# A change to a kernel

A Trainium2 kernel in Tile. Each change is traced through the code before it is run; then its result is given, and at the end why.

## The inputs

The reference program's inputs, by name, type and shape:

~~~text
x: float32 [625, 512]
src: int32 [20625]
dst: int32 [20625]
edge_type_4: int32 [20625]
edge_weight: float32 [20625]
L0_gnn_W_self: float32 [512, 512]
L0_gnn_b_self: float32 [512]
L0_gnn_W_rel: float32 [4, 512, 512]
L0_gnn_b_rel: float32 [4, 512]
L0_gnn_ln1_g: float32 [512]
L0_gnn_ln1_b: float32 [512]
L0_gnn_ln2_g: float32 [512]
L0_gnn_ln2_b: float32 [512]
L0_gnn_W_ffn1: float32 [512, 1024]
L0_gnn_b_ffn1: float32 [1024]
L0_gnn_W_ffn2: float32 [1024, 512]
L0_gnn_b_ffn2: float32 [512]
~~~

## The kernel

This version passes the check below. Parts that the changes do not touch are left out, as marked.

~~~python
from contextlib import ExitStack
import math
import concourse.bass as bass
import concourse.tile as tile
from concourse import mybir
from concourse.masks import make_identity
from concourse._compat import with_exitstack
F32 = mybir.dt.float32
F32R = mybir.dt.float32r
I32 = mybir.dt.int32
BF16 = mybir.dt.bfloat16
AF = mybir.ActivationFunctionType
# ... lines 13 to 16 left out
class EdgePlan:
    def __init__(self, n_nodes, n_tiles, n_free, nb):
# ... lines 19 to 28 left out
        self.inner = [b for b in range(nb) if b not in self.dense]
        self.order = [*self.dense, *self.inner]
        self.each = -(-n_nodes // nb)
        assert self.each < P
        self.first = [b * self.each for b in range(nb)]
        self.size = [min(self.each, n_nodes - n) for n in self.first]
        b0, b1 = self.inner[0], self.inner[-1]
# ... lines 36 to 41 left out
        for k in range(self.groups):
            unit = list(range(self.group0 + EG * k, self.group0 + EG * (k + 1)))
            lo, hi = self.row(window[unit[0]][0]), self.row(window[unit[-1]][1] - 1)
            bs = tuple(b for b in range(lo // P, hi // P + 1) if b in self.inner)
            if len(bs) == 1:
                limits = (bs[0] * P if bs[0] > b0 else 0, (bs[0] + 1) * P if bs[0] < b1 else nb * P)
            else:
                limits = (bs[0] * P + P // 2, bs[1] * P + P // 2)
                assert len(bs) == 2 and limits[0] <= lo and hi < limits[1]
# ... lines 51 to 54 left out
class Plan:
# ... lines 56 to 60 left out
    def op(self, engine, us, fn, after=(), take=(), give=(), lag=0.08, rank=None, order=False, level=None):
        o = Plan.Op()
        o.engine, o.us, o.fn, o.take, o.give, o.lag, o.rank, o.level = engine, us, fn, list(take), list(give), lag, rank, level
        if engine == "PE":
            o.lag = max(lag, Plan.BEHIND)
        o.after = [(a, a.us if order and a.engine == engine else a.us + (0.0 if a.engine == engine == "PE" else a.lag))
# ... lines 67 to 72 left out
    def emit(self):
        for o in reversed(self.ops):
            o.tail = o.us + o.lag + max((b.tail for b in o.nexts), default=0.0)
        order = self.times()
        for o in order:
            if o.fn:
                o.fn()
    def times(self):
        left, order, t = list(self.ops), [], 0.0
        free, buffers, back = {"POOL": 3.0}, dict(self.buffers), []
        ranks = {o: o.rank if o.rank else (4, -o.tail) for o in left}
        key = lambda o: (*(ranks[o] if o.level is None else (o.level, *ranks[o][1:])), o.n)
        while left:
# ... lines 86 to 89 left out
            for o in left:
                if free.get(o.engine, 0.0) > t + 1e-6 or any(buffers[k] < o.take.count(k) for k in o.take):
# ... lines 92 to 96 left out
            for o in can.values():
                if any(buffers[k] < o.take.count(k) for k in o.take):
                    continue
                o.at = t
                for k in o.take:
# ... lines 102 to 105 left out
                order.append(o)
# ... lines 107 to 111 left out
        return order
@with_exitstack
def gnn_layer(ctx, tc, x, edges, edge_groups, firsts, fourths, windows, w_self, w_rel, w_ffn1, w_ffn2, brel_in, rows_in, bf1_in, out, n_edges):
    nc = tc.nc
    N, D = out.shape
    R = w_rel.shape[0]
    F = w_ffn1.shape[1]
    NT = edges.shape[2]
    NB = -(-N // P)
# ... lines 121 to 124 left out
    ep = EdgePlan(N, NT, n_edges - N, NB)
    NG = ep.each
    NC = R * NB
    HOTS = 4
    OUTER = ep.dense
    inner = ep.inner
    B0 = inner[0]
    at_of = {b: n for n, b in enumerate(ep.order)}
    ND = len(OUTER)
    SL = windows.shape[1] // 4
    PE, DVE, ACT = mybir.EngineType.PE, mybir.EngineType.DVE, mybir.EngineType.Activation
    const = ctx.enter_context(tc.tile_pool(name="const", bufs=1))
# ... lines 137 to 165 left out
        nc.sync.dma_start(to, bass.AP(tensor=rows_in.tensor, offset=rows_in.offset + n0,
                                      ap=[[0, P], [1, n1 - n0]]))
# ... lines 168 to 201 left out
    GROUP0, GROUPS = ep.group0, ep.groups
    INNER = len(inner)
# ... lines 204 to 226 left out
    def node_constants():
# ... lines 228 to 231 left out
        for b in range(NB):
            n = ep.size[b]
            nc.vector.tensor_scalar(node_f[:n, at_of[b]:at_of[b] + 1], place[:n], float(ep.first[b]), None, op0=ALU.add)
            if b in inner:
# ... lines 236 to 284 left out
    KEPT = 9
# ... lines 286 to 324 left out
    limits = ep.limits
# ... lines 326 to 357 left out
    before = early.tile([P, 4, NB], F32, name="before")
# ... lines 359 to 367 left out
    def rows_of(table_, at, to, b0=0, b1=NB):
# ... lines 369 to 466 left out
    def group_columns():
# ... lines 468 to 471 left out
        nc.vector.scalar_tensor_tensor(inside, d, float((inner[-1] + 1) * P), wgt_g, op0=ALU.is_lt, op1=ALU.mult)
# ... lines 473 to 477 left out
    QT = 4
    UNIT = SL // 4
# ... lines 480 to 486 left out
    def slot_hots(d, u):
        of = turned_fields[d][:, :, u * UNIT:(u + 1) * UNIT]
        nb_, np_ = UNIT // TB, UNIT // TP
# ... lines 490 to 502 left out
    def slot_sums(d, u, q, low, high, place):
        if (d, u, q) == (d, 0, 0):
            sums_w[OUTER[d]] = const.tile([P, NC, P], F32, tag="sums_w", name=f"sums_w{d}", bufs=2)
# ... lines 506 to 508 left out
        for i in range(QT):
            t = q * QT + i
# ... lines 511 to 513 left out
    def empty_sums(d, u, q, p):
        n0 = 2 * (u * UNIT + q * QT)
        nc.vector.tensor_reduce(
            sums_w[OUTER[d]][:NG + 1, :, n0:n0 + 2 * QT].rearrange("p c (t h) -> p t h c", h=2),
            p[:NG + 1, :QT * 3 * 2 * NC].rearrange("p (t a h c) -> p t h c a", t=QT, a=3, h=2),
# ... lines 519 to 534 left out
    def first_norm(zi, name, got, pool_pow=False):
# ... lines 536 to 540 left out
        def centred():
            got["a"] = edge.tile([P, D], F32, tag="ow", name=f"za_{name}", bufs=OW)
            nc.vector.scalar_tensor_tensor(got["a"], zi, got["mean"], g1_bc, op0=ALU.subtract, op1=ALU.mult)
        def scaled():
            got["x1"] = edge.tile([P, D], F32, tag="ow", name=f"x1_{name}", bufs=OW)
            nc.vector.scalar_tensor_tensor(got["x1"], got["a"], got["t"][:, 1:2], b1_bc, op0=ALU.mult, op1=ALU.add)
        def bias():
# ... lines 548 to 550 left out
        return [("st", "DVE", 0.68, stats_, []), ("mean", "DVE", 0.36, mean_, ["st"])] + rs + [
            ("a", "DVE", 0.70, centred, ["mean"]), ("x1", "DVE", 0.72, scaled, ["a", "r3"]),
            ("bias", "DVE", 0.66, bias, ["x1"])]
# ... lines 554 to 562 left out
    def feed_forward(x1T_b, box, members, name, halves=False):
        cuts = (0, 3 * D // 4, D)
        nn = members[-1][0].stop
        pus = {}
        def up(f):
            pu = pus[f] = ps.tile([P, D], F32, tag="ps", name=f"pu_{name}_{f}")
            for k in range(KD):
                nc.tensor.matmul(pu[:, :nn], w1_sb[:, k, f * P:(f + 1) * P], x1T_b()[:, k, :nn],
                                 start=(k == 0), stop=(k == KD - 1))
        def act(f):
            nc.scalar.activation(box["gT"][:, f, :nn], pus[f][:, :nn], AF.Gelu, bias=bf1[:, f:f + 1])
        def down(i):
            at, zi, xi, store = members[i]
            n = at.stop - at.start
            cols = [slice(*c) for c in zip(cuts, cuts[1:])] if halves else [slice(0, D)]
            po, got = {}, {}
            def part(h, f0, f1):
                c = cols[h]
                w = c.stop - c.start
                if f0 == 0:
                    po[h] = ps.tile([P, D], F32, tag="ps", name=f"po_{name}_{i}_{h}")
                for f in range(f0, f1):
                    nc.tensor.matmul(po[h][:n, :w], box["gT"][:, f, at], w2_sb[:, f, c],
                                     start=(f == 0), stop=(f == KF - 1))
            def summed(h):
                c = cols[h]
                if h == 0:
                    got["y"] = edge.tile([P, D], F32, tag="ow", name=f"y_{name}_{i}", bufs=OW)
                    got["st"] = work.tile([P, 2, 6], F32, tag="bn", name=f"st_y{name}_{i}", bufs=HOTS)
                nc.vector.tensor_add(got["y"][:n, c], po[h][:n, :c.stop - c.start], zi[:n, c])
            def stats_(h):
                nc.vector.bn_stats(got["st"][:n, h, :], got["y"][:n, cols[h]])
            def mean_():
                got["mean"], got["t"] = aggregate(got["st"][:n, :len(cols), :], f"y{name}_{i}")
            def centred():
                got["a"] = edge.tile([P, D], F32, tag="ow", name=f"ya_{name}_{i}", bufs=OW)
                nc.vector.scalar_tensor_tensor(got["a"][:n], got["y"][:n], got["mean"], g2_bc[:n],
                                               op0=ALU.subtract, op1=ALU.mult)
            def scaled():
                for c in (slice(0, 5 * D // 8), slice(5 * D // 8, D)) if halves else cols:
                    nc.vector.scalar_tensor_tensor(got["y"][:n, c], got["a"][:n, c], got["t"][:, 1:2], xi[:n, c],
                                                   op0=ALU.mult, op1=ALU.add)
                    store(got["y"], c)
            n_f = 4 if halves else 2
            parts = [(h, f, f + n_f, n_f * 0.87 * (cols[h].stop - cols[h].start) / D, lambda h=h, f=f: part(h, f, f + n_f))
                     for h in range(len(cols)) for f in range(0, KF, n_f)]
            norm = []
            for h in range(len(cols)):
                w = (cols[h].stop - cols[h].start) / D
                norm.append((f"y{h}", "DVE", 0.66 * w, lambda h=h: summed(h),
                             [f"po{h}", "z"] + ([f"y{h - 1}"] if h else [])))
                norm.append((f"st{h}", "DVE", 0.70 * w, lambda h=h: stats_(h), [f"y{h}"]))
            norm.append(("mean", "DVE", 0.36, mean_, [f"st{h}" for h in range(len(cols))]))
            norm += [] if halves else rsqrt_steps(got, "mean")
            norm.append(("a", "DVE", 0.70, centred, ["mean"]))
            norm += root_steps(got, "mean") if halves else []
            norm.append(("scaled", "DVE", 0.72, scaled, ["a", "r3", "x"]))
            norm.append(("stored", "SP", 0.0, None, ["scaled"]))
            return parts, norm
        return [(lambda f=f: up(f), lambda f=f: act(f)) for f in range(KF)], [down(i) for i in range(len(members))]
    def store_block(b, o, c):
        n, at = ep.size[b], ep.first[b]
        whole = n if n == P else n // 16 * 16
        nc.sync.dma_start(out[at:at + whole, c], o[:whole, c])
        if whole < n:
            nc.scalar.dma_start(out[at + whole:at + n, c], o[whole:n, c])
    MS = 8
    WARM = 8
    ES = 6
    LAND = 3.0
    OHS = 3
    OW = 5
    GT = 2
    GATHER = 1.3
    SLACK = 1.2
    PAUSE = 200
    RUN = 4
    LATER = 0.3
    PARTED = 1, 2
    LA = 3
# ... lines 643 to 650 stand in the diff
        stats = x_stats(0)
        def next_norm(i):
            nonlocal stats
            if i < NB:
                pre_norm(i, stats)
            if i + 1 < NB:
                stats = x_stats(i + 1)
        warm = ps_one.tile([P, D], F32, tag="one", name="warm")
        for _ in range(WARM):
            nc.tensor.matmul(warm, zeros[:, :P], zeros, start=True, stop=True)
        next_norm(0)
        for k, n in ((0, 1), (1, 1), (2, 2)):
            transposed(hT[0][:, k:k + n, :], z[:, 0, k * P:(k + n) * P], f"h0_{k}")
        next_norm(1)
        hots, waiting, later, sums_now = {}, units[:EARLY], [], []
        for r in range(R):
            for i in range(NB):
                def next_transposed():
                    transposed(hT[i + 1], z[:, i + 1, :], f"h{i + 1}")
                    next_norm(i + 2 if i == 0 else i + 3)
                table_rows(r, i, next_transposed if r == 0 and i + 1 < NB else None)
                for d, u, q in sums_now:
                    p = slot_sums(d, u, q, *hots[d, u], ((ps_one, "one"), (ps_acc, "acc"), (ps_add, "add"), (ps_add, "add"))[q % 4])
                    empty_sums(d, u, q, p)
                sums_now = [later.pop(0) for _ in range(min(PER_ROW, len(later)))]
                if r == 0 and i < 3:
                    if i == 0:
                        next_norm(3)
                        find_tiles()
                    rows_of_tiles(2 * i, min(2 * i + 2, NB))
                if (r, i) == (0, 3):
                    find_windows()
                if (r, i) == (1, 0):
                    edge_columns()
                if (r, i) == (1, 1):
                    slot_weights(0, ND)
                    slot_fields()
                if (r, i) == (1, 4):
                    slot_weights(ND, NB)
                    slot_degrees()
                    degrees_turned = relation_degrees()
                if (r, i) == (2, 2):
                    degrees_turned()
                if (r, i) >= (1, 3) and waiting and len(later) + len(sums_now) <= PER_ROW:
                    d, u = waiting.pop(0)
                    if d not in turned_fields:
                        turn_fields(d)
                    hots[d, u] = slot_hots(d, u)
                    later += [(d, u, q) for q in range(UNIT // QT)]
                if (r, i) == (1, NB - 1):
                    group_columns()
                if r == 3 and i < KD:
                    nc.vector.tensor_add(ws_sb[:, i, i * P:(i + 1) * P], ws_sb[:, i, i * P:(i + 1) * P], ident)
                if (r, i) == (3, 0):
                    for g_bc in (g1_bc, g2_bc):
                        nc.vector.tensor_scalar(g_bc, g_bc, 1.0 / RS, None, op0=ALU.mult)
                if (r, i) == FIRST_AT:
                    first_edges()
                    load_first_edges()
                if (r, i) == (2, NB - 1):
                    set_limits(0)
                    set_limits(1)
                    total_outside = count_outside()
            later_loads(r)
        for d, u, q in sums_now + later:
            p = slot_sums(d, u, q, *hots[d, u], ((ps_one, "one"), (ps_acc, "acc"), (ps_add, "add"), (ps_add, "add"))[q % 4])
            empty_sums(d, u, q, p)
        for d in range(ND):
            if d not in turned_fields:
                turn_fields(d)
# ... lines 721 to 727 stand in the diff
    at_ = {}
    first_ready = op("DVE", 2.4, first_columns, rank=(0.3,), level=6)
    def read_outside():
        at_["outside"] = nc.values_load(n_out[0:1, 0:1], min_val=0, max_val=8 * P * NT)
    own = {}
    for n, b in enumerate(ep.order):
        first, second, added = self_part(b)
        rank = (2, 0.1 * n) if n < len(OUTER) else (5, n)
        s = op("PE", 1.735, first, take=["ps"], rank=rank)
        s = op("PE", 1.735, second, after=[s], give=["T"], lag=0.25, rank=rank)
        own[b] = op("DVE", 0.68, added, after=[s], give=["ps"], rank=(0.6,) if b in OUTER else None)
    shifted = {}
    for n, b in enumerate(ep.order):
        shifted[b] = op("DVE", 0.69, lambda b=b: nc.vector.tensor_add(xs[:, b, :], xs[:, b, :], b2_bc),
                        after=[own[b]], rank=(0.9, n), level=7)
    acc = {}
    adds = {b: [] for b in range(NB)}
    def pause():
        for _ in range(2):
            nc.gpsimd.memset(zeros[:, :PAUSE], 0.0)
    def gather(j, ms):
        ms[j] = edge.tile([P, D], F32, tag="ms", name=f"ms_{j}", bufs=MS)
        nc.gpsimd.indirect_dma_start(
            out=ms[j], out_offset=None, in_=table[:, :],
            in_offset=bass.IndirectOffsetOnAxis(ap=row_i[:, j:j + 1], axis=0))
    def first_row(j, ms, box):
        box["sum"] = ps_add.tile([P, D], F32, tag="add", name=f"ea_{j}")
        nc.scalar.activation(box["sum"], ms[j], AF.Copy, scale=wgt[:, j:j + 1])
    def high(j, box):
        box["high"] = edge.tile([P, D], F32R, tag="es", name=f"eh_{j}", bufs=ES)
        nc.scalar.copy(box["high"], box["sum"])
    def low(j, box):
        box["low"] = edge.tile([P, D], F32R, tag="es", name=f"el_{j}", bufs=ES)
        nc.vector.tensor_sub(box["low"], box["sum"], box["high"].bitcast(F32))
    def parted(k, units):
        return k % PARTED[1] < PARTED[0] and k + 3 < len(units)
    def row_added(j, ms, box, parts):
        k, q = divmod(j - GROUP0, EG)
        to = box["sum"]
        if q == EG - 1 and not parts:
            to = edge.tile([P, D], F32, tag="es", name=f"es_{j}", bufs=ES)
        nc.vector.scalar_tensor_tensor(to, ms[j], wgt_g[:, k, q - 1:q], box["sum"], op0=ALU.mult, op1=ALU.add)
        box["sum"] = to
    def edge_hots(bs, units, ohs):
        ng, j = len(units), units[0][0]
        ohs[0] = edge.tile([P, G, P], F32R, tag="oh", name=f"oh_{j}", bufs=OHS)
        d, row = (dst_f, node_row[:, bs[0] * P:(bs[0] + 1) * P]) if len(bs) == 1 else (dst_mod, node_row[:, :P])
        d = d[:, j:j + EG * ng].rearrange("p (k q) -> p k q", q=EG)[:, :, 0]
        nc.vector.tensor_tensor(
            ohs[0][:, :ng, :], d.unsqueeze(2).to_broadcast([P, ng, P]),
            row.unsqueeze(1).to_broadcast([P, ng, P]), op=ALU.is_equal)
    def edge_sum(bs, k, q, last, ohs, box):
        first = k == 0
        if first:
            acc[bs] = ps_acc.tile([P, D], F32, tag="acc", name=f"acc{bs[0]}_{len(bs)}")
            if len(bs) == 1:
                nc.tensor.matmul(acc[bs], deg_T[:, bs[0] - B0, :], brel, start=True, stop=False)
                first = False
        if "low" in box:
            nc.tensor.matmul(acc[bs], ohs[0][:, q, :], box["high"], start=first, stop=False)
            nc.tensor.matmul(acc[bs], ohs[0][:, q, :], box["low"], start=False, stop=last)
        else:
            nc.tensor.matmul(acc[bs], ohs[0][:, q, :].bitcast(F32), box["sum"], start=first, stop=last)
    def add_first(b, q, ms):
        nc.vector.scalar_tensor_tensor(z[:, b, :], ms[-b, q], x_on[:, b - B0, q:q + 1], z[:, b, :], op0=ALU.mult, op1=ALU.add)
    def gather_first(b, q, ms):
        ms[-b, q] = edge.tile([P, D], F32, tag="ms", name=f"ms_first{b}_{q}", bufs=MS)
        nc.gpsimd.indirect_dma_start(
            out=ms[-b, q], out_offset=None, in_=table[:, :],
            in_offset=bass.IndirectOffsetOnAxis(ap=x_row[:, b - B0, q:q + 1], axis=0))
    def add_to(b, of, rows_):
        nc.vector.scalar_tensor_tensor(z[rows_, b, :], of()[rows_, :], rdeg[rows_, at_of[b]:at_of[b] + 1], z[rows_, b, :],
                                       op0=ALU.mult, op1=ALU.add)
    H = P // 2
    ms = {}
    g_last, g_before, n = None, None, 0
    for bs, units_ in of_sum.items():
        m, k0 = None, 0
        for b in inner:
            if bs == ((b, b + 1) if b < inner[-1] else (b,)):
                for q in range(EG - 1):
                    g_last = op("POOL", GATHER, lambda b=b, q=q: gather_first(b, q, ms), after=[g_last, first_ready],
                                take=["ms"], lag=LAND, order=True, rank=(0, n))
                    adds[b].append(op("DVE", 0.75, lambda b=b, q=q: add_first(b, q, ms), after=[g_last, own[b]],
                                      give=["ms"], lag=SLACK, rank=(0.3, n)))
        for k, unit in enumerate(units_):
            box, needs, got = {}, [], []
            rank = (0, n)
            if k % G == 0:
                k0 = k
                some = units_[k:k + G]
                ohs = [None]
                hots_op = op("DVE", 0.17 * len(some) + 0.03, lambda bs=bs, some=some, ohs=ohs: edge_hots(bs, some, ohs),
                             after=[g_before], take=["oh"], rank=(0.5, n), level=0.01)
            for j in unit:
                if n and n % RUN == 0:
                    g_last = op("POOL", 0.5, pause, after=[g_last], order=True, rank=rank)
                g_before = g_last
                g_last = op("POOL", GATHER, lambda j=j: gather(j, ms), after=[g_last], take=["ms"], lag=LAND, order=True,
                            rank=rank)
                got.append(g_last)
                n += 1
            h = None
            for q, (j, g) in enumerate(zip(unit, got)):
                whole = q == len(unit) - 1
                if q == 0:
                    h = op("ACT", 0.69, lambda j=j, box=box: first_row(j, ms, box), after=[g],
                           take=["add"], give=["ms"], lag=SLACK, rank=rank)
                else:
                    parts = parted(k, units_)
                    h = op("DVE", 0.75, lambda j=j, box=box, parts=parts: row_added(j, ms, box, parts), after=[g, h],
                           take=["es"] if whole and not parts else [],
                           give=["ms"] + (["add"] if whole and not parts else []), lag=LATER, rank=rank, level=0.2)
                    if whole and parts:
                        h = op("ACT", 0.65, lambda j=j, box=box: high(j, box), after=[h], take=["es"], rank=rank, level=6)
                        h = op("DVE", 0.7, lambda j=j, box=box: low(j, box), after=[h], take=["es"], give=["add"], rank=rank, level=0.1)
            end = unit is units_[-1]
            parts = parted(k, units_)
            m = op("PE", (0.47 if parts else 0.87) + (0.87 if k == 0 and len(bs) == 1 else 0.0), lambda bs=bs, k=k, q=k - k0, end=end, ohs=ohs, box=box: edge_sum(bs, k, q, end, ohs, box),
                   after=[h, hots_op, m], take=["acc"] if k == 0 else [],
                   give=["es"] * (1 + parts) + (["oh"] if unit is some[-1] else []), lag=0.25, rank=rank, level=0.6)
        for q, b in enumerate(bs):
            half_ = slice(0, P) if len(bs) == 1 else slice(H, P) if q == 0 else slice(0, H)
            m = op("DVE", 0.72, lambda b=b, bs=bs, half_=half_: add_to(b, lambda: acc[bs], half_),
                   after=[m, own[b]], give=["acc"] if b == bs[-1] else [], rank=(0.3, n), level=0.45)
            adds[b].append(m)
    def chunk_load(b, c, n):
        t = edge.tile([P, CH, D], F32, tag="tr", name=f"tr_{b}_{c}", bufs=LA)
        kept.update({(b, c + k): t[:, k, :] for k in range(n)})
        nc.sync.dma_start(t[:NG + 1, :n, :], table[c * P:(c + n) * P, :].rearrange("(k p) d -> p k d", p=P)[:NG + 1])
    def chunk_sum(b, c, first, last):
        if first:
            acc[b,] = ps_one.tile([P, D], F32, tag="one", name=f"acc{b}")
        nc.tensor.matmul(acc[b,], sums_w[b][:NG + 1, c, :], kept[(b, c) if (b, c) in kept else c][:NG + 1],
                         start=first, stop=last)
    m, ld, t, here = {b: None for b in OUTER}, None, None, {}
    summed, h, e = {}, None, None
    def weights_of(d):
        nonlocal h, e
        for i, (dd, u) in enumerate(units):
            if dd != d or i < EARLY:
                continue
# ... lines 870 to 882 stand in the diff
        weights_of(d)
        order = (*stay, *range(NC - KEPT)) if d != 1 else (*range(NC - KEPT), *stay)
        for c in order:
            if c not in stay and (b, c) not in here:
                n = min(CH, NC - KEPT - c)
                ld = op("SP", 0.3, lambda b=b, c=c, n=n: chunk_load(b, c, n), after=[ld], take=["tr"], lag=6.2, order=True,
                        rank=(0, i))
                here.update({(b, c + k): ld for k in range(n)})
            first, last = m[b] is None, c == order[-1]
# ... lines 892 to 898 stand in the diff
                op("PE", 0.1, read_outside, after=[t, m[b]], rank=(2, 2.165), level=0.45)
            i += 1
    for b in OUTER:
        adds[b].append(op("DVE", 0.72, lambda b=b: add_to(b, lambda: acc[b,], slice(0, P)),
                          after=[m[b], own[b]], give=["one"], rank=(0.4,)))
    turned = {}
    sums_done = {}
    x1T = {}
    def copy_turned(p, b):
        x1T[b] = const.tile([P, KD, P], F32, tag="T", name=f"x1T_{b}", bufs=NB)
        nc.scalar.copy(x1T[b], p[0])
    for b in range(NB):
        got, dep = {}, adds[b]
        steps = first_norm(z[:, b, :], b, got, pool_pow=(b == inner[-1]))
        made = {}
        for name, eng, us, fn, needs in steps:
# ... lines 915 to 921 stand in the diff
        turned[b] = op("ACT", 0.62, lambda p=p, b=b: copy_turned(p, b), after=[t], take=["T"], give=["ps"], rank=None)
        sums_done[b] = made["bias"]
    d_last = down_last = None
    turned_g2, root_of = [], const.tile([P, 1], F32, name="root_of")
    for blocks in together:
        members, n = [], 0
        last = blocks == together[-1]
        for b in blocks:
            nb_ = ep.size[b]
            members.append((slice(n, n + nb_), z[:, b, :], xs[:, b, :], lambda o, c, b=b: store_block(b, o, c)))
            n += nb_
        box = {}
        def new_gT(box=box, name=blocks[0]):
            box["gT"] = edge.tile([P, KF, P], F32, tag="gT", name=f"gT_{name}", bufs=GT)
        ups, downs = feed_forward(lambda b=blocks[0]: x1T[b], box, members, blocks[0], halves=last)
        gel = []
        for f, (up, act) in enumerate(ups):
            d_last = op("PE", 1.66 if len(blocks) > 1 else 0.89,
                        (lambda up=up, new_gT=new_gT: (new_gT(), up())) if f == 0 else up,
                        after=[turned[b] for b in blocks] + [d_last], take=["ps"] + (["gT"] * 2 if f == 0 else []),
                        give=["T"] if f == KF - 1 else [], rank=None, level=4.5)
            gel.append(op("ACT", 0.46 if len(blocks) > 1 else 0.37, act, after=[d_last], give=["ps"], rank=None))
        if last:
            turned_g2 = [op("DVE", 0.4, lambda: nc.vector.tensor_scalar(g2_bc, g2_bc, -RS / 2, None, op0=ALU.mult),
                            after=turned_g2),
                         op("ACT", 1.5, lambda: nc.scalar.activation(root_of, ones, AF.Sqrt), after=gel)]
        for i, (parts, norm) in enumerate(downs):
            made, d = {}, d_last
            behind = down_last
            for h, f0, f1, us, fn in parts:
                d = op("PE", us, fn, after=gel[f0:f1] + [d, behind], take=["ps"] if f0 == 0 else [],
                       give=["gT"] * (2 // len(downs)) if f1 == KF and h == parts[-1][0] else [], rank=None)
                made[f"po{h}"] = down_last = d
            made["z"] = sums_done[blocks[i]]
# ... lines 956 to 962 stand in the diff
    with tc.manual_schedule(engines={PE, DVE, ACT, mybir.EngineType.Pool, mybir.EngineType.SP}):
        todo.emit()
    with tc.If(at_["outside"] > 0):
        dg = const.tile([P, NB], F32, name="dg_all")
        nc.vector.memset(dg, 0.0)
        nc.vector.memset(z, 0.0)
        nc.vector.tensor_scalar(g2_bc, g2_bc, -2 / RS, None, op0=ALU.mult)
        with tc.For_i(0, NT, 1) as j:
            gi = const.tile([P, 1], I32, name="gi")
            nc.vector.tensor_copy(gi, row_i[:, bass.ds(j, 1)])
            gw = const.tile([P, 2], F32, name="gw")
            nc.vector.tensor_copy(gw[:, 0:1], ed[:, 1, bass.ds(j, 1)])
            gm = edge.tile([P, D], F32, tag="ow", name="gm", bufs=OW)
            nc.gpsimd.indirect_dma_start(
                out=gm, out_offset=None, in_=table[:, :],
                in_offset=bass.IndirectOffsetOnAxis(ap=gi[:, 0:1], axis=0))
            gt = const.tile([P, 1], I32, name="gt")
            nc.vector.tensor_scalar(gw[:, 1:2], typ_f[:, bass.ds(j, 1)], float(NP), float(NG), op0=ALU.mult, op1=ALU.add)
            nc.vector.tensor_copy(gt, gw[:, 1:2])
            gb = edge.tile([P, D], F32, tag="ow", name="gb", bufs=OW)
            nc.gpsimd.indirect_dma_start(
                out=gb, out_offset=None, in_=table[:, :],
                in_offset=bass.IndirectOffsetOnAxis(ap=gt[:, 0:1], axis=0))
            nc.vector.tensor_add(gm, gm, gb)
            nc.vector.tensor_copy(gw[:, 1:2], wgt[:, bass.ds(j, 1)])
            go = edge.tile([P, NP], F32, tag="gT", name="go", bufs=GT)
            nc.vector.tensor_scalar(go, node_row, gw[:, 0:1], gw[:, 1:2],
                                    op0=ALU.is_equal, op1=ALU.mult)
            pd = ps.tile([P, D], F32, tag="ps", name="pd")
            for b in range(NB):
                pg = ps_one.tile([P, D], F32, tag="one", name=f"pg{b}")
                nc.tensor.matmul(pg[:NG], go[:, b * NG:(b + 1) * NG], gm, start=True, stop=True)
                nc.vector.tensor_add(z[:NG, b, :], z[:NG, b, :], pg[:NG])
                nc.tensor.matmul(pd[:NG, b:b + 1], go[:, b * NG:(b + 1) * NG], ones, start=True, stop=True)
            nc.vector.tensor_add(dg[:NG], dg[:NG], pd[:NG, :NB])
        nc.vector.tensor_scalar(dg, dg, 1.0, None, op0=ALU.max)
        nc.vector.reciprocal(dg, dg)
        with tc.For_i(0, NB, 1) as b:
            xb = edge.tile([P, D], F32, tag="ms", name="xb", bufs=MS)
            nc.sync.dma_start(xb, x[bass.ds(b * NG, P), :])
            st = work.tile([P, 6], F32, tag="bn", name="st_again", bufs=HOTS)
            nc.vector.bn_stats(st, xb)
            mean, rt = aggregate(st, "x_again")
            rsqrt_pow(rt)
            zb = edge.tile([P, D], F32, tag="ms", name="zb", bufs=MS)
            nc.vector.tensor_scalar(zb, xb, mean, 0.0, op0=ALU.subtract, op1=ALU.max)
            nc.vector.tensor_add(xb, xb, b2_bc)
            hT_ = const.tile([P, KD, P], F32, tag="T", name="hT_again", bufs=NB)
            transposed(hT_, zb, "h_again")
            pz = ps.tile([P, D], F32, tag="ps", name="pz_again")
            for k in range(KD):
                nc.tensor.matmul(pz, hT_[:, k, :], ws_sb[:, k, :], start=(k == 0), stop=(k == KD - 1))
            nc.vector.scalar_tensor_tensor(zb, pz, rt[:, 1:2], bself_bc, op0=ALU.mult, op1=ALU.add)
            rd = work.tile([P, 1], F32, tag="rd", name="rd")
            nc.vector.tensor_copy(rd, dg[:, bass.ds(b, 1)])
            ext = edge.tile([P, D], F32, tag="ms", name="ext", bufs=MS)
            nc.vector.tensor_copy(ext, z[:, bass.ds(b, 1), :].rearrange("p b d -> p (b d)"))
            nc.vector.scalar_tensor_tensor(zb, ext, rd, zb, op0=ALU.mult, op1=ALU.add)
            got = {}
            for _, _, _, step, _ in first_norm(zb, "again", got):
                step()
            x1T_ = const.tile([P, KD, P], F32, tag="T", name="x1T_again", bufs=NB)
            transposed(x1T_, got["x1"], "x1_again")
            box = {"gT": edge.tile([P, KF, P], F32, tag="gT", name="gT_again", bufs=GT)}
            ups, downs = feed_forward(
                lambda: x1T_, box,
                [(slice(0, P), zb, xb, lambda o, c: nc.sync.dma_start(out[bass.ds(b * NG, NG), :], o[:NG]))], "again")
            for up, act in ups:
                up()
                act()
            for parts, norm in downs:
                for *_, step in parts:
                    step()
                for _, _, _, step, _ in norm:
                    if step:
                        step()
_WS = ["L0_gnn_W_self", "L0_gnn_W_rel", "L0_gnn_W_ffn1", "L0_gnn_W_ffn2"]
_ROWS = ["L0_gnn_b_self", "L0_gnn_ln1_g", "L0_gnn_ln1_b", "L0_gnn_ln2_g",
         "L0_gnn_ln2_b", "L0_gnn_b_ffn2"]
_OUTS = [((625, 512), "float32")]
def kernel(**inputs):
# ... lines 1044 to 1051 left out
    def tiled(v, fill):
        v = _np.concatenate([v, _np.full(nt * P - n_edges, fill, v.dtype)])
        v = v.reshape(nt, P).copy()
        at = slice(ep.group0, ep.group0 + EG * ep.groups)
        v[at] = v[at].reshape(ep.groups, P, EG).transpose(0, 2, 1).reshape(EG * ep.groups, P)
# ... lines 1057 to 1059 left out
    ep = EdgePlan(n_nodes, nt, n_edges - n_nodes, -(-n_nodes // P))
    fields = _np.stack([padded(a["src"], 0), padded(a["dst"], n_nodes - 1), padded(a["edge_type_4"], 0),
                        padded(a["edge_weight"], 0).view(_np.int32)], axis=1)
    fields = fields[ep.group0 * P:(ep.group0 + EG * ep.groups) * P].reshape(ep.groups * P, 4 * EG)
# ... lines 1064 to 1075 left out
    brel = _np.pad(a["L0_gnn_b_rel"], ((0, 0), (0, (P - ep.each - 1) * a["x"].shape[1])))
# ... lines 1077 to 1090 left out
~~~

## The check

Each version is built for the chip and then run in the instruction-level simulator with its race detector on. The run must end, and the outputs must be finite and agree with the reference within bounds. A version can fail by a data race, a semaphore race, a deadlock, NaN or inf, wrong values, a read of memory that it has not written, or a refusal by the build. The simulator fills memory that was never written with NaN and refuses most reads of bytes that still belong to an earlier tile. Tile gives a tile its slot at its first write; tiles of one tag take their slots in the order in which the code first writes them, while other ready work may be reordered; a deadlock over slots is found when the kernel is built.

## Change 1, to the kernel above

~~~diff
--- before.py
+++ after.py
@@ -643,8 +643,8 @@
     CH = 2
     FIRST_AT = (2, 3)
     units = [(d, u) for d in range(ND) for u in range(SL // UNIT)]
-    EARLY = 5
-    PER_ROW = 2
+    EARLY = 7
+    PER_ROW = 3
     with tc.manual_schedule(engines={PE, DVE, ACT, mybir.EngineType.Pool}):
         nc.scalar.activation(gelu_of, ones, AF.Gelu)
         node_constants()
@@ -721,7 +721,7 @@
     early_stack.close()
     edge = ctx.enter_context(tc.tile_pool(name="edge", bufs=3))
     of_sum = ep.of_sum
-    together = [[b] for b in ep.order]
+    together = [[b] for b in (*OUTER[:-1], *inner[:-1], OUTER[-1], inner[-1])]
     G = 4
     todo = Plan(dict(ms=MS, es=ES, oh=OHS, tr=LA, ps=4, acc=1, one=1, add=2, ow=2 * OW, gT=2 * GT, T=0, low=2))
     op = todo.op
@@ -870,13 +870,13 @@
             box = {}
             free = m[OUTER[d - 2]] if d >= 2 and u == 0 else None
             h = op("DVE", 2.9, lambda d=d, u=u, box=box: box.update(hots=slot_hots(d, u)), after=[h], take=["low"],
-                   rank=(0.55, i), level=0.4)
+                   rank=(0.55, i), level=0.18)
             for q in range(UNIT // QT):
                 mm = op("PE", 0.33, lambda d=d, u=u, q=q, box=box: box.update(p=slot_sums(d, u, q, *box["hots"], (ps, "ps"))),
                         after=[h, e, free], take=["ps"], give=["low"] if q == UNIT // QT - 1 else [], lag=0.25,
                         rank=(2, 1 + 0.01 * i), level=0.55)
                 e = op("DVE", 0.57, lambda d=d, u=u, q=q, box=box: empty_sums(d, u, q, box["p"]), after=[mm], give=["ps"],
-                       rank=(0.5, i), level=0.4)
+                       rank=(0.5, i), level=0.18)
             summed[d] = e
     stay, i = list(range(NC - KEPT, NC)), 0
     for d, b in enumerate(OUTER):
@@ -892,7 +892,7 @@
             m[b] = op("PE", 0.87, lambda b=b, c=c, first=first, last=last: chunk_sum(b, c, first, last),
                       after=[m[b], here.get((b, c)), summed.get(d)], take=["one"] if first else [],
                       give=["tr"] if (b, c) in here and (c % CH == CH - 1 or c == NC - KEPT - 1) else [], lag=0.25,
-                      rank=(2, 2 + 0.01 * i), level=4.5)
+                      rank=(2, 2 + 0.01 * i), level=4.4)
             if i == 8:
                 t = op("PE", 0.1, lambda: total_outside(), after=[m[b], first_ready], take=["ps"], give=["ps"], lag=2.0, rank=(2, 2.085))
             if i == 16:
@@ -915,7 +915,7 @@
             made[name] = op(eng, us, fn, after=[made[a] for a in needs] if needs else dep + [own[b]],
                             lag=1.0 if name == "x1" and b != inner[-1] else 0.08, take=["ow"] * (2 if name in ("a", "x1") else 0),
                             give=["ow"] * {"x1": 2, "bias": 1}.get(name, 0),
-                            rank=(0.4,) if b in OUTER and name != "bias" else None)
+                            rank=(0.4, b), level=None if name == "bias" else 0.05)
         p = [None]
         t = op("PE", 0.46, lambda got=got, p=p, b=b: p.__setitem__(0, turn(got["x1"], f"x1_{b}")),
                after=[made["x1"]], take=["ps"], give=["ow"], rank=(1,))
@@ -956,7 +956,7 @@
             made["x"] = shifted[blocks[i]]
             for name, eng, us, fn, needs in norm:
                 made[name] = op(eng, us, fn, after=[made[a] for a in needs] + (turned_g2 if last and name == "mean" else []),
-                                take=["ow"] * (2 if name in ("y0", "a") else 0),
+                                level=0.15 if name[0] == "y" else None, take=["ow"] * (2 if name in ("y0", "a") else 0),
                                 give=["ps"] if name[0] == "y" else ["ow"] * 4 if name == "stored" else [], rank=None)
             if not last:
                 turned_g2.append(made["a"])
~~~

### Trace

1. Hunks in order.
 - `EARLY` 5→7, `PER_ROW` 2→3: which slot units are built in the row loop, how many `slot_sums` go per row; touches `hots`, `sums_w` (tag "sums_w", bufs=2), PSUM tags "one", "acc", "add".
 - `together`: block order of the feed-forward; touches tags "T", "gT", "ow", "ps" by order only.
 - `weights_of`: level 0.4→0.18 on two DVE ops; its skip `i < EARLY` now reads 7.
 - `chunk_sum`: level 4.5→4.4 on PE.
 - first norm: rank `(0.4, b)`, level 0.05 except for "bias".
 - second norm: level 0.15 on the "y" steps.

2. Sizes needed for the first hunk. `_OUTS` gives 625 nodes. The constants `i < KD` under `r == 3` show that R is at least 4. With P = 128, NB = ceil(625/128) = 5; `L0_gnn_W_rel` [4, 512, 512] gives R = 4 exactly, so NC = R·5 = 20. `empty_sums` writes columns `n0:n0 + 2 * QT` with `n0 = 2 * (u * UNIT + q * QT)`; the four units of a block cover 2·SL columns. `chunk_sum` reads `sums_w[b][:NG + 1, c, :]`, all 128. For the units to fill the tile, SL = 64 and UNIT = 16, so `UNIT // QT` = 4 sums per unit. Per d there are `SL // UNIT` = 4 units.

3. Which units are early? `units[:EARLY]` was (0,0),(0,1),(0,2),(0,3),(1,0). It is now also (1,1),(1,2). Question: does the row loop reach all seven? A unit is popped only by `if (r, i) >= (1, 3) and waiting and len(later) + len(sums_now) <= PER_ROW`, at most one per row. The rows from (1,3) to (3,4) number 2 + 5 + 5 = 12.

4. The loop by hand with PER_ROW = 3. The order within a row is: emit `sums_now`; take `min(PER_ROW, len(later))` from `later`; then the pop test.
 - (1,3): later empty, total 0; pops (0,0); later = 4.
 - (1,4): sums_now = 3, later = 1, total 4 > 3; no pop.
 - (2,0): emits three; sums_now = 1, later = 0, total 1; pops (0,1); later = 4.
 - (2,1): emits one; sums_now = 3, later = 1, total 4; no pop.
 - (2,2): pops (0,2). (2,3): no pop.
 - (2,4): pops (0,3). (3,0): total 4, no pop.
 - (3,1): pops (1,0). (3,2): no pop.
 - (3,3): pops (1,1); later = 4.
 - (3,4): emits one of the earlier pop's remains if any; sums_now = 3, later = 1, total 4; no pop.
 Six pops in all. The entry (1,2) is still in `waiting` when the loop ends.

5. Check the old constants against the same reading. With PER_ROW = 2: (1,3) pops; (1,4) has 2 + 2 = 4 > 2; (2,0) has 2 + 0 = 2 ≤ 2 and pops. The period is also two rows, six opportunities, and five units needed, the last at (3,1). So the reading agrees with the passing kernel, and the raised PER_ROW does not shorten the period: four sums taken three at a time still need two rows.

6. Correction to the wording at (3,4) in step 4: at (3,3) the row emits three sums of (1,0) and leaves one in `sums_now`; (3,4) emits that one, then takes three of (1,1). Nothing changes in the count of pops.

7. Does anything later build (1,2)? After the loop, `for d, u, q in sums_now + later` emits the four sums of (1,1) only. The next loop calls `turn_fields(d)` for missing d, which makes fields, not sums. Then comes `early_stack.close()` at the head of the next hunk. `waiting` is not read again in printed lines. In `weights_of`, `if dd != d or i < EARLY: continue` skips index 6, which is (1,2), because EARLY is now 7. So neither phase runs `slot_hots(1, 2)` or its `slot_sums`.

8. What bytes stay unwritten? For u = 2, n0 = 2·(32 + 4q) = 64, 72, 80, 88, each 8 wide: columns 64 to 95 of `sums_w[OUTER[1]]`, for all 20 c and partitions 0 to NG. The tile is created at `(d, u, q) == (d, 0, 0)` by `const.tile(..., tag="sums_w", bufs=2)`; d = 1 is the second tile of a two-slot tag, hence a fresh slot, not the reuse of d = 0. Lines 506 to 508 stand left out; the printed writer is `empty_sums`, whose four units exactly tile the 128 columns. For ND ≥ 2 the second block exists; `if d != 1` in `order` is written for it.

9. Who reads them? `chunk_sum` for b = OUTER[1] uses `sums_w[b][:NG + 1, c, :]` as the stationary operand, all 128 columns. Its dependency `summed.get(d)` is set to `e` after unit (1,3), so the schedule does not stall; the matmul just reads. The 32 columns give 32 rows of `acc[b,]`, and `add_to` over `slice(0, P)` carries them into `z`.

10. Slots of the hots in the new rhythm: (0,2) at (2,2) would reuse the first pair, whose last sum was emitted at (2,1). Two units are alive at most, as with "low" = 2. That place holds.

11. PSUM places: q % 4 selects one, acc, add, add; three sums per row take one, acc and add, each emptied by `empty_sums` right after its `slot_sums`. No ring is asked for a second live tile before its emptying is in the code.

12. The planner hunks. Ranks become tuples such as (0.05, b, n) and (0.15, -tail, n); all entries are numbers, so sorting works. `together` still ends in `inner[-1]`, so `last` and `halves` pick the same block, and `OUTER[:-1]` with `OUTER[-1]` covers each block once. Levels only shift choices among ready ops; `take` and `give` are unchanged. Could first norms hoard "ow"? Five "a" steps at once would hold 10 and block every "x1", but "x1" follows its "a" at the same level and the blocks' `adds` end at different times. Most of the planner's lines 86 to 111 are left out, so this stays a small possibility.

13. Weighing. The skipped unit (1,2) is met on every schedule: bytes of a fresh tile that no printed line writes, read by PE. The simulator's fill makes the values NaN, but the first event is the read itself, ahead of any NaN in the output. A zeroing in the unseen lines would turn it into wrong values. A stall in the planner over "ow" is only possible. The forecast is a read of never written memory.

Verdict before the run: it reads memory that it has not written, or goes out of bounds (chance of passing: 4 in 100).

### Result

The version read memory that it had not written, or went out of bounds.

~~~text
RuntimeError: Attempt to read data for sbuf tensor sums_w1_703 (id: 115) accessed memory that's partially uninitialized
~~~

## Trying a fix

Steps 7 to 9 found this fault. The message's sums_w1_703 is the `sums_w1` tile of step 8, partly uninitialized in columns 64 to 95 through `EARLY = 7`. Six pops fit, so `EARLY = 6` hands index 6 to `weights_of`, leaving the loop's slot order alone.

~~~diff
--- before.py
+++ after.py
@@ -644,5 +644,5 @@
     FIRST_AT = (2, 3)
     units = [(d, u) for d in range(ND) for u in range(SL // UNIT)]
-    EARLY = 7
+    EARLY = 6
     PER_ROW = 3
     with tc.manual_schedule(engines={PE, DVE, ACT, mybir.EngineType.Pool}):
~~~

The row loop pops exactly (0,0) to (1,1), and the tail loop emits what is left of (1,1). `weights_of` then builds (1,2) and (1,3), so all 128 columns are written before `chunk_sum`. The loop's emitted order stays the same. The planner gains one `slot_hots` and four sums, which moves its order under the new levels; a slot deadlock or a second fault hidden behind the read is the remaining risk. Chance of passing: 80 in 100.

The patched version passed the check.

The pass confirms that index 6 was the gap: `weights_of` now builds (1,2), and all 128 columns are written. The patch cures the fault. It gives up one of the two units that the change moved into the row loop; `PER_ROW = 3` and the planner hunks stay, none of them proven alone. The patched version was not run on a chip.

## Why change 1 failed

The rule comes from the code: every unit below `EARLY` must be popped by the row loop, since `weights_of` drops it. The passing kernel was protected by `EARLY = 5` against six possible pops.

A chip's output would be harmed (not run): stale bytes would enter `acc[b,]`, and `add_to` carries them into `z`.

The trace in hindsight. The forecast was right. Steps 4 and 7 decided it, and the pop rows and the old-constant check in step 5 recount correctly.

Step 11's "three sums per row" is false: rows alternate three and one, as step 4's own counts show.

Step 2 inferred R and SL, of which SL's value is not printed; step 8 left lines 506 to 508 open, and the message settles that no zeroing covers the gap. Step 10 took the pair's slot count from "low" = 2, a guess, and step 12 rested on unseen planner lines. Its possible "ow" stall did not stop the patched version, which keeps those hunks.

To carry over. When a constant decides which of two phases builds a piece, and a paced loop does the first phase, run that loop by hand to its end and check that its queue is empty, because the second phase skips whatever the constant covers.
